# A change to a kernel

A Trainium2 kernel in raw Bass. Each change is traced through the code before it is run; then its result is given, and at the end why.

## The inputs

The reference program's inputs, by name, type and shape:

~~~text
L0_attn_x: float32 [4, 1024, 128]
L0_attn_log_A_real: float32 [128, 64]
L0_attn_A_imag: float32 [128, 64]
L0_attn_C_re: float32 [128, 64]
L0_attn_C_im: float32 [128, 64]
L0_attn_log_dt: float32 [128]
L0_attn_D: float32 [128]
L0_attn_ln_w: float32 [128]
L0_attn_ln_b: float32 [128]
L0_ffn_Wg: float32 [8, 128]
L0_ffn_W1: float32 [8, 341, 128]
L0_ffn_W2: float32 [8, 341, 128]
L0_ffn_W3: float32 [8, 128, 341]
L1_attn_W_query: float32 [128, 128]
L1_attn_W_key: float32 [128, 128]
L1_attn_W_value: float32 [128, 128]
L1_ffn_Wg: float32 [128, 8]
L1_ffn_bg: float32 [8]
L1_ffn_Wt: float32 [128, 1]
L1_ffn_bt: float32 [1]
L1_ffn_W1: float32 [8, 128, 512]
L1_ffn_b1: float32 [8, 512]
L1_ffn_W2: float32 [8, 512, 128]
L1_ffn_b2: float32 [8, 128]
~~~

## The kernel

This version passes the check below. Parts that the changes do not touch are left out, as marked.

~~~python
import math
from contextlib import ExitStack
import numpy as np
import concourse.bass as bass
from concourse import mybir
F32 = mybir.dt.float32
F32R = mybir.dt.float32r
ALU = mybir.AluOpType
ACT = mybir.ActivationFunctionType
AX = mybir.AxisListType
B, L, H = 4, 1024, 128
N = 64
P = 128
G = L // P
W = B * P
E = 8
HID0 = 341
J0 = -(-HID0 // P)
HID1 = 512
J1 = HID1 // P
LN_EPS = 1e-5
THRESHOLD = 0.125
T = G * B
NC = (2 * B * L - E) // W + E
WA, WC = 2 * HID0, 2 * HID0 + J0 * P
assert NC % 2 == 1
GW = 10
UN1 = E * J1
QKV, GATE1 = 2 * E * HID1, 2 * E * HID1 + 3 * P
STAGES = 4
SCALE = float(1.0 / np.sqrt(np.float32(H)))
LO = 32
LAGS = 2 * LO
HH = H // 2
CH = 16
KC = HH // CH
C = 512
CT = C // P
M = C // P
MAGIC = 1.5 * 2.0 ** 23
MAGIC_13 = 1.5 * 2.0 ** 10
TWO_PI = 6.283185
# ... lines 43 to 48 left out
    def __init__(self, sem):
        self.sem, self.n = sem, 0
    def mark(self, instruction):
        instruction.then_inc(self.sem, 1)
        self.n += 1
        return self.n
def program(nc, x, state_params, log_dt, skip, ln_w, ln_b, wg0, w0, lag_row,
            dft_fwd, dft_inv, wqkv, wg1, gate_bias, w1_1, b1, w2_1, b2, out):
    ctx = ExitStack()
    with ctx:
        def sb(name, shape, dt=F32):
            return ctx.enter_context(nc.sbuf_tensor(name, shape, dt))
        def sem(name):
            return ctx.enter_context(nc.semaphore(name))
        kernel_dram = nc.dram_tensor("kernel_dram", (H, LO, LO), F32).ap()
        gates_dram = nc.dram_tensor("gates_dram", (T, E, P), F32).ap()
        x_slots = nc.dram_tensor("x_slots", (NC * W, H), F32).ap()
        y_slots = nc.dram_tensor("y_slots", (NC * W, H), F32).ap()
        WCOLS = 2 * E * HID1 + 3 * P + GW + 6
        w_hi = sb("w_hi", [P, WCOLS], F32R)
        w_lo = sb("w_lo", [P, WCOLS], F32R)
        xn = sb("xn", [P, G, W])
        acc = sb("acc", [P, G, W])
        gate2 = sb("gate2", [P, 2, T])
        slot = sb("slot", [P, 2, T], mybir.dt.int32)
        expert_of = sb("expert_of", [P, NC], mybir.dt.int32)
        ident = sb("ident", [P, P])
        stats = sb("stats", [P, 2 * B, 6])
        eps = sb("eps", [P, 1])
        gates = sb("gates", [P, G * B, E])
# ... lines 79 to 84 left out
        mid = sb("mid", [P, 6, 2 * B])
        mid_mv = sb("mid_mv", [P, 2, B, 2])
        phase = ExitStack()
        def tmp(name, shape, dt=F32):
            return phase.enter_context(nc.sbuf_tensor(name, shape, dt))
# ... lines 90 to 99 left out
        before = tmp("before", [P, P])
# ... lines 101 to 106 left out
        slot_f = tmp("slot_f", [P, 2, T])
        expert_f = tmp("expert_f", [P, NC])
        kc = tmp("kc", [P, 2, 7, CH, LAGS])
        kg = tmp("kg", [P, 2, 4, CH, LO])
        k_out = tmp("k_out", [LO, 2, 2, CH, LO])
        tk = kc[:, 0].rearrange("p a b c -> p (a b c)")
        phase.close()
        phase = ExitStack()
        wraw = tmp("wraw", [P, 2, WC])
        xc = tmp("xc", [P, 2, 4, P])
        xct_hi = tmp("xct_hi", [P, 2, W], F32R)
        xct_lo = tmp("xct_lo", [P, 2, W], F32R)
        wc = tmp("wc", [P, 2, 2, WC], F32R)
        act = tmp("act", [P, 2, W])
        hid = tmp("hid", [P, J0, W])
        hid_hi = tmp("hid_hi", [P, J0, W], F32R)
        hid_lo = tmp("hid_lo", [P, J0, W], F32R)
        yo = tmp("yo", [P, 2, 4, P])
        phase.close()
        phase = ExitStack()
        fwd = tmp("fwd", [P, CT, 2, C])
        prod = tmp("prod", [P, 8, W])
        inv = tmp("inv", [P, M, 2, C])
        z = tmp("z", [P, M, 2, 2, W])
        khat = tmp("khat", [P, M, 4, P])
        xs = tmp("xs", [P, 2, W])
        xn1 = tmp("xn1", [P, 2, W])
        vec_rows = tmp("vec_rows", [P, 3, P])
        k_nat = z[:, 3, 0].rearrange("p a b -> p (a b)")
        k_t = z[:, 2, 0].rearrange("p a b -> p (a b)").rearrange("p (t h) -> p t h", h=P)
        phase.close()
        phase = ExitStack()
        xt1_hi = tmp("xt1_hi", [P, G, W], F32R)
        xt1_lo = tmp("xt1_lo", [P, G, W], F32R)
        attention = phase
        phase = ExitStack()
        q_hi = tmp("q_hi", [P, 2, L], F32R)
        q_lo = tmp("q_lo", [P, 2, L], F32R)
        k_hi = tmp("k_hi", [P, L], F32R)
        k_lo = tmp("k_lo", [P, L], F32R)
        v_hi = tmp("v_hi", [P, G, P], F32R)
        v_lo = tmp("v_lo", [P, G, P], F32R)
        prob = tmp("prob", [P, 2, L])
        pt_hi = tmp("pt_hi", [P, 2, G, 2 * P], F32R)
        pt_lo = tmp("pt_lo", [P, 2, G, 2 * P], F32R)
        sm = tmp("sm", [P, 2, 4])
        phase.close()
        phase = ExitStack()
        hid1 = tmp("hid1", [P, 4, W])
        hid1_hi = tmp("hid1_hi", [P, 4, W], F32R)
        hid1_lo = tmp("hid1_lo", [P, 4, W], F32R)
        gate_row1 = tmp("gate_row1", [P, 4, W])
        part1 = tmp("part1", [P, 2, W])
        final = tmp("final", [P, 2, W])
        phase.close()
        attention.close()
        lg, eq, k2, oh1, oh2, member, rank, count_a, count_b = (
            tk[:, i * T * E:(i + 1) * T * E].rearrange("p (t e) -> p t e", e=E) for i in range(9))
        m1, p1, m2, p2 = (tk[:, 9 * T * E + i * T:9 * T * E + (i + 1) * T] for i in range(4))
        ps = ctx.enter_context(nc.psum_tensor("ps", [P, 8, W], F32))
        x_in = [sem(f"x_in{g}") for g in range(G)]
        small_in = sem("small_in")
        stats_done = sem("stats_done")
        top2_done = sem("top2_done")
        gate2_done = sem("gate2_done")
        zeros_done = sem("zeros_done")
        zeros_out = sem("zeros_out")
        member_done = sem("member_done")
        counted = sem("counted")
        slots_done = sem("slots_done")
        scattered = sem("scattered")
        ident_done = sem("ident_done")
        pool_step = sem("pool_step")
        dve_step = sem("dve_step")
        trig_done = sem("trig_done")
        root_done = sem("root_done")
# ... lines 183 to 207 left out
        hid_lo_done = sem("hid_lo_done")
        chunk_done = sem("chunk_done")
        y_half_copied = sem("y_half_copied")
        y_copied = sem("y_copied")
        y_stored = [sem(f"y_stored{i}") for i in range(2)]
        first_in = sem("first_in")
        second_in = [sem(f"second_in{g}") for g in range(G)]
        kernel_in = sem("kernel_in")
        fwd_in = sem("fwd_in")
        inv_in = sem("inv_in")
        rows_in = sem("rows_in")
        biases_in = sem("biases_in")
# ... lines 220 to 233 left out
        y_done = sem("y_done")
        r_done = sem("r_done")
        mid_stats = sem("mid_stats")
        root1_done = sem("root1_done")
        norm1_done = sem("norm1_done")
        scaled_done = sem("scaled_done")
        xb_done = sem("xb_done")
        x1_done = sem("x1_done")
        mid_stats2 = sem("mid_stats2")
        root2_done = sem("root2_done")
        xn1_done = sem("xn1_done")
        xt1_done = sem("xt1_done")
# ... lines 246 to 284 left out
        block = ctx.enter_context(nc.Block())
        def all_chunks(engine, body):
            body(0, 0, 0)
            with engine.Fori(0, (NC - 3) // 2) as i:
                body(i * 2 + 1, i, 1)
                body(i * 2 + 2, i + 1, 0)
            body(NC - 2, (NC - 2) // 2, 1)
            body(NC - 1, (NC - 1) // 2, 0)
        is_first = lambda q: isinstance(q, int) and q == 0
        is_last = lambda q: isinstance(q, int) and q == NC - 1
        y_parts = ps[:, 4:6].rearrange("p a (t i c) -> p (a t) i c", t=2, i=2)
        width0 = lambda j: min(P, HID0 - j * P)
# ... lines 297 to 301 left out
        def qkv_piece(m):
            if m < 4:
                return 0, m
            b, i = divmod(m - 4, 6)
            return (b, 4 + i) if i < 2 else (b + 1, i - 2)
        def qkv_after(n):
            m = 4 + 6 * (n // G) + n % G - 1
            return m if 1 <= n % G <= 6 and m < 6 * B else None
        def qkv_dst(m, q, k, v):
            b, i = qkv_piece(m)
            half = slice((i % 2) * C, (i % 2 + 1) * C)
            return q[:, b % 2, half] if i < 2 else k[:, half] if i < 4 else v[:, 4 * (i - 4):4 * (i - 3)]
        def qkv_src(m):
            bank = ps[:, (7, 4, 5, 2)[m] if m < 4 else 7]
            return bank if qkv_piece(m)[1] < 4 else bank.rearrange("p (t e) -> p t e", t=4)
        def turned_dst(pt, n, a):
            return pt[:, n // 2 % 2, 4 * a:4 * a + 4, (n % 2) * P:(n % 2 + 1) * P]
        def turned_src(a):
            return ps[:, 4 + a].rearrange("p (t j) -> p t j", t=4)
        @block.sync
        def _(sp):
            for g in range(G):
                sp.dma_start(xn[:, g, :].rearrange("p (b h) -> p b h", b=B),
                             x[:, g * P:(g + 1) * P, :].rearrange("b p h -> p b h")).then_inc(x_in[g], 16)
            sp.dma_start(small[:], state_params).then_inc(small_in, 16)
# ... lines 327 to 332 left out
            blank = x_slots.rearrange("(p r) h -> p (r h)", p=P).rearrange("p (a w) -> p a w", w=W)
            blanks = [(a, min(a + 2, NC)) for a in range(0, NC, 2)]
            for n, (src, view, col, cols) in enumerate(pieces1):
                if n >= STAGES:
                    sp.wait_ge(w1_lo_done, n - STAGES + 1)
                sp.dma_start(view(wst1[:, n % STAGES, 0:cols]), src).then_inc(wst1_in[n % STAGES], 16)
                if n < len(blanks):
                    a, b_ = blanks[n]
# ... lines 341 to 344 left out
            def w_load(q, s):
                e = sp.value_load(expert_of[0:1, bass.ds(q, 1)], min_val=0, max_val=E - 1)
                sp.dma_start(wraw[:, s], w0[bass.ds(e, 1)].rearrange("a p w -> p (a w)")).then_inc(wraw_in[s], 16)
            sp.wait_ge(slots_done, 3)
            sp.wait_ge(w1_lo_done, len(pieces1))
            sp.wait_ge(zeros_out, 16 * -(-NC // 2))
            for q in range(2):
                w_load(q, q)
# ... lines 353 to 357 left out
                                 k_out[:, c % 2, half]).then_inc(k_stored[c % 2], 16)
            rows_of = lambda a, q: a[bass.ds(q * W, W)].rearrange("(p t) h -> p t h", t=4)
            def x_load(q, s):
                sp.dma_start(xc[:, s], rows_of(x_slots, q)).then_inc(xc_in[s], 16)
            sp.wait_ge(scattered, 16 * 2 * T)
            for q in range(2):
                x_load(q, q)
                sp.sem_inc(y_stored[q], 16)
            def y_store(q, s):
                sp.wait_ge(y_copied, q + 1)
                sp.dma_start(rows_of(y_slots, q), yo[:, s]).then_inc(y_stored[s], 16)
            def chunk_loads(q, k, s):
                if not (isinstance(q, int) and q + 2 >= NC):
                    sp.wait_ge(xct_done, q + 1)
                    x_load(q + 2, s)
                    sp.wait_ge(up_lo_done, q + 1)
                    sp.wait_ge(down_lo_done, q + 1)
                    w_load(q + 2, s)
                if not is_first(q):
                    y_store(q - 1, 1 - s)
            all_chunks(sp, chunk_loads)
            y_store(NC - 1, 0)
            sp.wait_ge(chunk_done, NC)
            for n in range(2):
                sp.wait_ge(k_stored[n], 16 * KC)
            sp.dma_start(k_nat, kernel_dram.rearrange("h m n -> h (m n)")).then_inc(kernel_in, 16)
            sp.dma_start(fwd[:], dft_fwd).then_inc(fwd_in, 16)
            sp.dma_start(vec_rows[:, 0], skip.partition_broadcast(P)).then_inc(rows_in, 16)
            sp.dma_start(vec_rows[:, 1], ln_w.partition_broadcast(P)).then_inc(rows_in, 16)
            sp.dma_start(vec_rows[:, 2], ln_b.partition_broadcast(P)).then_inc(rows_in, 16)
            sp.dma_start(inv[:], dft_inv).then_inc(inv_in, 16)
            for g in range(G):
                if g >= 2:
                    sp.wait_ge(x1_done, g - 1)
                sp.dma_start(xs[:, g % 2].rearrange("p (b h) -> p b h", b=B),
                             x[:, g * P:(g + 1) * P, :].rearrange("b p h -> p b h")).then_inc(xs_in[g % 2], 16)
            sp.wait_ge(gates1_copied, 1)
            sp.dma_start(gates_dram.rearrange("(a t) e p -> (t e) a p", a=2), gates_t).then_inc(gates_out, 16)
            sp.wait_ge(gates_out, 16)
            sp.wait_ge(up1_done, 1)
            sp.wait_ge(pv_copied, B * G // 2)
            def gate1_load(g, e):
                src = gates_dram[bass.ds(g * B, B), e, :].partition_broadcast(P)
                sp.dma_start(gate_row1[:, e % 4, :].rearrange("p (b t) -> p b t", b=B), src).then_inc(gate1_in[e % 4], 16)
            for e in range(4):
                gate1_load(0, e)
            def gate1_loads(g, last):
                for e in range(E):
                    sp.wait_ge(part1_done, g * E + e + 1)
                    if e < 4:
                        gate1_load(g, e + 4)
                    elif not last:
                        gate1_load(g + 1, e - 4)
                    if last and e < G - 1:
                        store(e)
            def store(g):
                sp.wait_ge(added_done, g + 1)
                sp.dma_start(out[:, g * P:(g + 1) * P, :].rearrange("b p h -> p b h"),
                             final[:, g % 2].rearrange("p (b h) -> p b h", b=B)).then_inc(stored[g % 2], 16)
# ... lines 417 to 423 left out
        def _(pool):
# ... lines 425 to 438 left out
            rows = lambda a, t: a[:, t // B, (t % B) * P:(t % B + 1) * P]
            pool.wait_ge(zeros_out, 16 * -(-NC // 2))
            pool.wait_ge(slots_done, 3)
            for t in range(T):
                for k in range(2):
                    nc.gpsimd.indirect_dma_start(x_slots, of_slots(k, t), rows(xn, t), None).then_inc(scattered, 16)
            def hidden_low(q, j):
                pool.wait_ge(hid_done, q * J0 + j + 1)
                f = width0(j)
                nc.gpsimd.tensor_tensor(hid_lo[0:f, j], hid[0:f, j], hid_hi[0:f, j].bitcast(F32),
                                        ALU.subtract).then_inc(hid_lo_done, 1)
            def up_low(q, s):
                pool.wait_ge(up_hi_done, q + 1)
                nc.gpsimd.tensor_tensor(wc[:, s, 1, 0:WA], wraw[:, s, 0:WA], wc[:, s, 0, 0:WA].bitcast(F32),
                                        ALU.subtract).then_inc(up_lo_done, 1)
            def chunk_low(q, k, s):
                hidden_low(q, 0)
                if not is_last(q):
                    up_low(q + 1, 1 - s)
                hidden_low(q, 1)
                hidden_low(q, 2)
            up_low(0, 0)
            all_chunks(pool, chunk_low)
            for n in range(2):
                pool.wait_ge(y_stored[n], 16 * (1 + (NC + 1 - n) // 2))
            for t in range(T):
                nc.gpsimd.indirect_dma_start(rows(acc, t), None, y_slots, of_slots(0, t)).then_inc(first_in, 16)
            pool.wait_ge(z_ready, M)
            def second_outputs(g):
                for t in range(g * B, (g + 1) * B):
                    nc.gpsimd.indirect_dma_start(rows(prod, t), None, y_slots, of_slots(1, t)).then_inc(second_in[g], 16)
            second_outputs(0)
            pool.wait_ge(rows_in, 48)
# ... lines 472 to 476 left out
            def skip_term(g):
                nc.gpsimd.tensor_tensor(for_batch(xn[:, g]), for_batch(xn[:, g]), row(0), ALU.mult).then_inc(skip_done, 1)
            skip_term(0)
            for g in range(G):
# ... lines 481 to 486 left out
                pool.wait_ge(norm1_done, g + 1)
                nc.gpsimd.tensor_tensor(for_batch(xn[:, g]), for_batch(xn[:, g]), row(1), ALU.mult).then_inc(scaled_done, 1)
            for n in range(B * G):
                pool.wait_ge(inverse_done, n + 1)
# ... lines 491 to 493 left out
        def _(act_e):
            copy = lambda dst, src: nc.scalar.activation(dst, src, ACT.Copy)
            w_next = [0]
            def weights(count):
                for n in range(w_next[0], min(w_next[0] + count, len(pieces1))):
                    _, _, col, cols = pieces1[n]
                    act_e.wait_ge(wst1_in[n % STAGES], 16 * (n // STAGES + 1))
                    copy(w_hi[:, col:col + cols], wst1[:, n % STAGES, 0:cols]).then_inc(w1_hi_done, 1)
                    w_next[0] = n + 1
# ... lines 503 to 519 left out
            def k_copy(c):
                for half in range(2):
                    act_e.wait_ge(k_mm_done, 2 * c + half + 1)
                    if c >= 2 and half == 0:
                        act_e.wait_ge(k_stored[c % 2], 32 * (c // 2))
                    copy(k_out[:, c % 2, half], ps[0:LO, 4 + 2 * (c % 2) + half].rearrange("p (a b) -> p a b", a=CH)).then_inc(k_copied, 1)
# ... lines 526 to 539 left out
            def up_high(q, k, s):
                act_e.wait_ge(wraw_in[s], (k + 1) * 16)
                copy(wc[:, s, 0, 0:WA], wraw[:, s, 0:WA]).then_inc(up_hi_done, 1)
            def down_high(q, s):
                if not (isinstance(q, int) and q < 2):
                    act_e.wait_ge(chunk_done, q - 1)
                copy(wc[:, s, 0, WA:WC], wraw[:, s, WA:WC]).then_inc(down_hi_done, 1)
            def input_high(q, s):
                act_e.wait_ge(xct_done, q + 1)
                copy(xct_hi[:, s], ps[:, 6]).then_inc(xct_hi_done, 1)
            def output_half(q, k, s):
                act_e.wait_ge(chunk_done, q + 1)
                act_e.wait_ge(y_stored[s], (k + 1) * 16)
                copy(yo[:, s], y_parts[:, :, 1]).then_inc(y_half_copied, 1)
            def chunk_act(q, k, s):
# ... lines 555 to 568 left out
            act_e.wait_ge(tables_done, 2 * KC)
            act_e.wait_ge(w1_lo_done, len(pieces1))
            up_high(0, 0, 0)
            down_high(0, 0)
            input_high(0, 0)
            all_chunks(act_e, chunk_act)
            output_half(NC - 1, (NC - 1) // 2, 0)
            act_e.wait_ge(k_t_done, 1)
            for a in range(2):
                copy(k_t[:, 4 * a:4 * a + 4], ps[:, a].rearrange("p (t h) -> p t h", t=4)).then_inc(k_t_copied, 1)
            for m in range(M):
                act_e.wait_ge(khat_mm, m + 1)
                copy(khat[:, m].rearrange("p (c r) h -> p r c h", c=2),
                     ps[:, 4 + m].rearrange("p (r c h) -> p r c h", r=2, c=2)).then_inc(khat_copied, 1)
            def root(i, signal, wait):
                act_e.wait_ge(*wait)
                nc.scalar.activation(mid[:, 2 * i, 0:B], mid_mv[:, i, :, 1], ACT.Sqrt, bias=eps[:]).then_inc(signal, 1)
            def high_part(g):
                act_e.wait_ge(xt1_done, g + 1)
                copy(xt1_hi[:, g], ps[:, 4 + g % 2]).then_inc(xt1_hi_done, 1)
            for g in range(G):
                root(0, root1_done, (mid_stats, g + 1))
                if g >= 1:
                    high_part(g - 1)
                root(1, root2_done, (mid_stats2, g + 1))
            high_part(G - 1)
            def qkv_high(m):
                act_e.wait_ge(qkv_mm, m + 1)
                copy(qkv_dst(m, q_hi, k_hi, v_hi), qkv_src(m)).then_inc(qkv_hi_done, 1)
            def turned_high(n):
                for a in range(2):
                    act_e.wait_ge(pt_done, 2 * n + a + 1)
                    copy(turned_dst(pt_hi, n, a), turned_src(a)).then_inc(pt_hi_done, 1)
            def softmax_exp(n):
                act_e.wait_ge(max_done, n + 1)
                nc.scalar.activation(prob[:, n % 2], ps[:, 2 * (n % 2):2 * (n % 2) + 2].rearrange("p a w -> p (a w)"), ACT.Exp,
                                     bias=sm[:, n % 2, 1:2], scale=SCALE, accum_out=sm[:, n % 2, 2:3]).then_inc(exp1_done, 1)
            def attended(k):
                act_e.wait_ge(pv_done, k + 1)
                b, t = divmod(2 * k, G)
                copy(acc[:, t:t + 2, b * P:(b + 1) * P], ps[:, 6, 0:2 * P].rearrange("p (t j) -> p t j", t=2)).then_inc(pv_copied, 1)
            for m in range(4):
                qkv_high(m)
            softmax_exp(0)
            softmax_exp(1)
            for n in range(B * G):
# ... lines 615 to 630 left out
            def hidden1(g):
                for u in range(UN1):
                    act_e.wait_ge(up1_done, g * UN1 + u + 1)
                    nc.scalar.activation(hid1[:, u % 4], ps[:, u % 4], ACT.Gelu_apprx_tanh, bias=b1_sb[:, u:u + 1])
                    nc.scalar.activation(hid1_hi[:, u % 4], ps[:, u % 4], ACT.Gelu_apprx_tanh,
                                         bias=b1_sb[:, u:u + 1]).then_inc(hid1_done, 1)
# ... lines 637 to 639 left out
        def _(dve):
# ... lines 641 to 644 left out
            K = lambda i: ks[:, i]
            a_im, c_re, c_im = small[:, 1], small[:, 2], small[:, 3]
            step.mark(nc.vector.memset(eps[:], LN_EPS))
            def inverse_root(r, var, t):
                v = step.mark(nc.vector.reciprocal(r, r))
                need(v)
                v = step.mark(tt(t, r, r, mul))
                need(v)
                v = step.mark(stt(t, var, LN_EPS, t, add, mul))
                need(v)
                v = step.mark(ts(t, t, -0.5, 1.5, mul, add))
                need(v)
                v = step.mark(tt(r, r, t, mul))
                need(v)
            def moments0(g, signal=False):
                dve.wait_ge(x_in[g], 16)
                for b in range(B):
                    st = (g % 2) * B + b
                    v = step.mark(nc.vector.bn_stats(stats[:, st], xn[:, g, b * P:(b + 1) * P]))
                need(v)
                for b in range(B):
                    last = nc.vector.bn_aggr(mv[:, g * B + b], stats[:, (g % 2) * B + b])
                if signal:
                    last.then_inc(stats_done, 1)
                else:
                    step.mark(last)
            def normalise0(half):
                t = slice(half * T // 2, (half + 1) * T // 2)
                dve.wait_ge(root_done, half + 1)
                inverse_root(rstd[:, t], mv[:, t, 1], newton[:, t])
                for g in range(half * G // 2, (half + 1) * G // 2):
                    for b in range(B):
                        t = g * B + b
                        v = nc.vector.tensor_scalar(xn[:, g, b * P:(b + 1) * P], xn[:, g, b * P:(b + 1) * P],
                                                    mv[:, t, 0:1], rstd[:, t:t + 1], sub, mul)
                    v.then_inc(xn_ready, 1)
# ... lines 681 to 690 left out
            X, NN, R, PP = pair(1), pair(5), pair(7), pair(9)
# ... lines 692 to 771 left out
            step.mark(nc.vector.tensor_copy(rank, before_in_tile))
            src, dst, d = count_a, count_b, 1
            while d < T:
                need(step.n)
                step.mark(nc.vector.tensor_copy(dst[:, 0:d], src[:, 0:d]))
                step.mark(tt(dst[:, d:], src[:, d:], src[:, :T - d], add))
                src, dst, d = dst, src, 2 * d
            need(step.n)
            v = step.mark(tt(dst, src, in_tile, sub))
            R_ = lambda i: route[:, i]
            step.mark(ts(R_(0), src[:, T - 1], 1.0 / W, (W - 1) / 2.0 / W, mul, add))
            need(step.n)
            step.mark(tt(rank, rank, dst, add))
# ... lines 785 to 803 left out
            v = step.mark(nc.vector.reduce_sum(slot_f[:, 1], oh2, AX.X))
            done = eq.rearrange("p t e -> p (t e)")[:, 0:NC * E].rearrange("p (q e) -> p q e", e=E)
            v2 = step.mark(tt(done, lagv[:, 0:NC].unsqueeze(2).broadcast_to((P, NC, E)),
                              R_(a).unsqueeze(1).broadcast_to((P, NC, E)), ALU.is_ge))
            need(v2)
            nc.vector.tensor_copy(slot[:, 0], slot_f[:, 0]).then_inc(slots_done, 1)
# ... lines 810 to 850 left out
            FH, FL, AR, CTR, CTI, NCTR = K(15), K(16), K(4), K(19), K(22), K(21)
# ... lines 852 to 894 left out
            def input_low(q, s):
                dve.wait_ge(xct_hi_done, q + 1)
                tt(xct_lo[:, s], ps[:, 6], xct_hi[:, s].bitcast(F32), sub).then_inc(xct_lo_done, 1)
            def down_low(q, s):
                dve.wait_ge(down_hi_done, q + 1)
                tt(wc[:, s, 1, WA:WC], wraw[:, s, WA:WC], wc[:, s, 0, WA:WC].bitcast(F32), sub).then_inc(down_lo_done, 1)
            def output(q, s):
                dve.wait_ge(y_half_copied, q + 1)
                tt(yo[:, s], yo[:, s], y_parts[:, :, 0], add).then_inc(y_copied, 1)
            def chunk_hidden(q, k, s):
                for j in range(J0):
                    f, r = width0(j), (s + j) % 2
                    dve.wait_ge(act_done, q * J0 + j + 1)
                    tt(hid[0:f, j], act[0:f, r], ps[0:f, 2 + r], mul)
                    tt(hid_hi[0:f, j], act[0:f, r], ps[0:f, 2 + r], mul).then_inc(hid_done, 1)
                    if j == 1:
                        if not is_first(q):
                            output(q - 1, 1 - s)
                        if not is_last(q):
                            input_low(q + 1, 1 - s)
                    if j == 2 and not is_last(q):
                        down_low(q + 1, 1 - s)
            dve.wait_ge(scattered, 16 * 2 * T)
            dve.wait_ge(k_copied, 2 * KC)
            down_low(0, 0)
            input_low(0, 0)
            all_chunks(dve, chunk_hidden)
            output(NC - 1, 0)
            dve.wait_ge(khat_copied, M)
            for half, (o_re, o_im) in enumerate(((sub, add), (add, sub))):
                m = slice(2 * half, 2 * half + 2)
                tt(khat[:, m, 2], khat[:, m, 2], khat[:, m, 1], o_re).then_inc(khat_ready, 1)
                tt(khat[:, m, 3], khat[:, m, 3], khat[:, m, 0], o_im).then_inc(khat_ready, 1)
            dve.wait_ge(khat_ready, 4)
            for m in range(M):
                X = lambda c, ri: ps[:, 4 * (m % 2) + 2 * c + ri].rearrange("p (b h) -> p b h", b=B)
                KH = lambda kind: khat[:, m, kind].unsqueeze(1).broadcast_to((P, B, P))
                wide3 = lambda a: a.rearrange("p (b h) -> p b h", b=B)
                Z = lambda c, ri: z[:, m, c, ri]
                T_ = lambda i: prod[:, i]
                dve.wait_ge(x_hat_done, m + 1)
                if m:
                    dve.wait_ge(z_ready, m)
                for dst, c, ri, kind in ((Z(0, 0), 0, 0, 0), (T_(0), 0, 1, 1), (Z(0, 1), 0, 0, 1), (T_(1), 0, 1, 0),
                                           (Z(1, 0), 0, 0, 2), (T_(2), 0, 1, 3), (Z(1, 1), 0, 0, 3), (T_(3), 0, 1, 2),
                                           (T_(4), 1, 0, 0), (T_(5), 1, 1, 1), (T_(6), 1, 0, 1), (T_(7), 1, 1, 0)):
                    v = tt(wide3(dst), X(c, ri), KH(kind), mul)
                v.then_inc(products_done, 1)
                dve.wait_ge(products_done, m + 1)
                tt(Z(0, 0), Z(0, 0), T_(0), sub)
                tt(Z(0, 1), Z(0, 1), T_(1), add)
                step.mark(tt(Z(1, 0), Z(1, 0), T_(2), sub))
                step.mark(tt(Z(1, 1), Z(1, 1), T_(3), add))
                step.mark(tt(T_(4), T_(4), T_(5), sub))
                v = step.mark(tt(T_(6), T_(6), T_(7), add))
                need(v)
                tt(Z(1, 0), Z(1, 0), T_(4), add)
                tt(Z(1, 1), Z(1, 1), T_(6), add).then_inc(z_ready, 1)
            def moments(src, i, signal):
                for b in range(B):
                    v = step.mark(nc.vector.bn_stats(stats[:, b], src[:, b * P:(b + 1) * P]))
                need(v)
                for b in range(B):
                    last = nc.vector.bn_aggr(mid_mv[:, i, b], stats[:, b])
                last.then_inc(signal, 1)
            def normalise(dst, src, i, signal):
                inverse_root(mid[:, 2 * i, 0:B], mid_mv[:, i, :, 1], mid[:, 2 * i + 1, 0:B])
                for b in range(B):
                    c = slice(b * P, (b + 1) * P)
                    last = ts(dst[:, c], src[:, c], mid_mv[:, i, b, 0:1], mid[:, 2 * i, b:b + 1], sub, mul)
                last.then_inc(signal, 1)
            def residual(g):
                dve.wait_ge(skip_done, g + 1)
                dve.wait_ge(y_done, g + 1)
                tt(xn[:, g], ps[:, g % 2], xn[:, g], add).then_inc(r_done, 1)
                dve.wait_ge(r_done, g + 1)
                moments(xn[:, g], 0, mid_stats)
            def first_norm(g):
                dve.wait_ge(root1_done, g + 1)
                normalise(xn[:, g], xn[:, g], 0, norm1_done)
            def layer0_sum(g):
                dve.wait_ge(xb_done, g + 1)
                if g == 0:
                    dve.wait_ge(first_in, 16 * T)
                dve.wait_ge(second_in[g], 16 * B)
                for k, y in enumerate((acc, prod)):
                    if k:
                        need(v)
                    for b in range(B):
                        c = slice(b * P, (b + 1) * P)
                        v = step.mark(stt(xs[:, g % 2, c], y[:, g, c], gate2[:, k, g * B + b:g * B + b + 1], xs[:, g % 2, c], mul, add))
                dve.wait_ge(scaled_done, g + 1)
                need(v)
                tt(xn[:, g], xn[:, g], xs[:, g % 2], add).then_inc(x1_done, 1)
                dve.wait_ge(x1_done, g + 1)
                moments(xn[:, g], 1, mid_stats2)
            def second_norm(g):
                dve.wait_ge(root2_done, g + 1)
                normalise(xn1[:, g % 2], xn[:, g], 1, xn1_done)
            def low1(g):
                dve.wait_ge(xt1_hi_done, g + 1)
                tt(xt1_lo[:, g], ps[:, 4 + g % 2], xt1_hi[:, g].bitcast(F32), sub).then_inc(xt1_lo_done, 1)
            for g in range(G):
                residual(g)
                if g >= 1:
                    second_norm(g - 1)
                first_norm(g)
                if g >= 1:
                    low1(g - 1)
                layer0_sum(g)
            second_norm(G - 1)
            low1(G - 1)
            def qkv_low(m):
                dve.wait_ge(qkv_hi_done, m + 1)
                tt(qkv_dst(m, q_lo, k_lo, v_lo), qkv_src(m), qkv_dst(m, q_hi, k_hi, v_hi).bitcast(F32), sub).then_inc(qkv_lo_done, 1)
            def row_max(n):
                s = n % 2
                dve.wait_ge(s_done, n + 1)
                v = step.mark(nc.vector.reduce_max(sm[:, s, 0:1], ps[:, 2 * s:2 * s + 2].rearrange("p a w -> p (a w)"), AX.X))
                need(v)
                ts(sm[:, s, 1:2], sm[:, s, 0:1], -SCALE, None, mul).then_inc(max_done, 1)
            def inverse_sum(n):
                s = n % 2
                dve.wait_ge(exp1_done, n + 1)
                nc.vector.reciprocal(sm[:, s, 3:4], sm[:, s, 2:3]).then_inc(inverse_done, 1)
                dve.wait_ge(inverse_done, n + 1)
                ts(prob[:, s, 0:C], prob[:, s, 0:C], sm[:, s, 3:4], None, mul).then_inc(prob_done[0], 1)
            def turned_low(n):
                for a in range(2):
                    dve.wait_ge(pt_hi_done, 2 * n + a + 1)
                    tt(turned_dst(pt_lo, n, a), turned_src(a), turned_dst(pt_hi, n, a).bitcast(F32), sub).then_inc(pt_lo_done, 1)
            gw, thr = gl[:, :, 0:E], gl[:, :, E:E + 1]
            per_token = lambda i: gs[:, i].unsqueeze(2).broadcast_to((P, T, E))
            def gate_logits():
                dve.wait_ge(biases_in, 48)
                dve.wait_ge(logits1_done, G)
                v = step.mark(tt(gl[:], ps[:, 6, 0:T * GW].rearrange("p (t e) -> p t e", e=GW),
                                 bias1[:].unsqueeze(1).broadcast_to((P, T, GW)), add))
                need(v)
                v = step.mark(nc.vector.reduce_max(gs[:, 0], gw, AX.X))
                need(v)
                tt(gw, gw, per_token(0), sub).then_inc(gate_soft, 1)
# ... lines 1037 to 1074 left out
            def weigh1(g, e):
                dve.wait_ge(gate1_in[e % 4], 16 * (2 * g + e // 4 + 1))
                dve.wait_ge(expert1_done, g * E + e + 1)
                stt(part1[:, e % 2], ps[:, 4 + e % 2], b2_sb[:, e:e + 1], gate_row1[:, e % 4], add, mul).then_inc(part1_done, 1)
            def join1(g, e):
                a = acc[:, bass.ds(g, 1), :].rearrange("p a w -> p (a w)")
                dve.wait_ge(part1_done, g * E + e + 1)
                if e:
                    dve.wait_ge(join1_done, g * E + e)
                tt(a, a, part1[:, e % 2], add).then_inc(join1_done, 1)
            def add_final(g):
                if g >= 2:
                    dve.wait_ge(stored[g % 2], 16 * (g // 2))
                dve.wait_ge(final_done, g + 1)
                tt(final[:, g % 2], ps[:, 6 + g % 2], xn[:, g], add).then_inc(added_done, 1)
            def hidden1(g, first=False, last=False):
                for u in range(UN1):
# ... lines 1092 to 1111 left out
        def _(pe):
            mm = nc.tensor.matmul
            def three(dst, a_hi, a_lo, b_hi, b_lo, first=True, last=True):
                mm(dst, a_lo, b_hi, start=first, stop=False)
                mm(dst, a_hi, b_lo, start=False, stop=False)
                return mm(dst, a_hi, b_hi, start=False, stop=last)
            pe.wait_ge(ident_done, 1)
            pe.wait_ge(small_in, 80)
            def logits(g):
                pe.wait_ge(xt_copied, g + 1)
                for b in range(B):
                    o = ps[:, 2, (g * B + b) * E:(g * B + b + 1) * E]
                    last = mm(o, xt[:, g % 2, b * P:(b + 1) * P], wg0_sb[:], start=True, stop=True)
                last.then_inc(logits_done, 1)
            for g in range(G):
                pe.wait_ge(xn_ready, g + 1)
                for b in range(B):
                    last = nc.tensor.transpose(ps[:, g % 2, b * P:(b + 1) * P], xn[:, g, b * P:(b + 1) * P], ident[:])
                last.then_inc(xt_done, 1)
                if g >= 1:
# ... lines 1132 to 1135 left out
            chosen = member.rearrange("p t e -> p (t e)")
            mm(ps[:, 3, 0:T * E], before[:], chosen, start=True, stop=True)
            mm(ps[:, 3, T * E:2 * T * E], ones[:], chosen, start=True, stop=True).then_inc(counted, 1)
            for c in range(KC):
                pe.wait_ge(tables_done, 2 * c + 2)
                if c >= 2:
                    pe.wait_ge(k_copied, 2 * c - 2)
                for half in range(2):
                    states = slice(half * N, (half + 1) * N)
                    for h in range(CH):
                        o = ps[0:LO, 4 + 2 * (c % 2) + half, h * LO:(h + 1) * LO]
                        mm(o, kg[states, c % 2, 0, h, :], kc[states, c % 2, 5, h, 0:LO], start=True, stop=False)
                        last = mm(o, kg[states, c % 2, 1, h, :], kc[states, c % 2, 6, h, 0:LO], start=False, stop=True)
                    last.then_inc(k_mm_done, 1)
            def turn_inputs(q, k, s):
                pe.wait_ge(xc_in[s], (k + 1) * 16)
                for t in range(4):
                    last = nc.tensor.transpose(ps[:, 6, t * P:(t + 1) * P], xc[:, s, t], ident[:])
                last.then_inc(xct_done, 1)
            def up(s, j):
                f, r = width0(j), (s + j) % 2
                for bank, col in ((r, 0), (2 + r, HID0)):
                    w = slice(col + j * P, col + j * P + f)
                    last = three(ps[0:f, bank], wc[:, s, 0, w], wc[:, s, 1, w], xct_hi[:, s], xct_lo[:, s])
                last.then_inc(up_done, 1)
            def down(q, s, j):
# ... lines 1162 to 1168 left out
                for t in range(4):
                    o = ps[:, 4 + t // 2, (t % 2) * 2 * P:(t % 2 + 1) * 2 * P].rearrange("p (i c) -> p i c", i=2)
                    mm(o, hid_lo[0:f, j, t * P:(t + 1) * P], w, start=(j == 0 and t % 2 == 0), stop=False)
                    last = mm(o, hid_hi[0:f, j, t * P:(t + 1) * P], w, start=False, stop=(j == J0 - 1 and t % 2 == 1))
                if j == J0 - 1:
                    last.then_inc(chunk_done, 1)
            def chunk_products(q, k, s):
                for j in range(J0):
# ... lines 1177 to 1193 left out
            up(0, 1)
            all_chunks(pe, chunk_products)
            pe.wait_ge(kernel_in, 16)
            for t in range(G):
                last = nc.tensor.transpose(ps[:, t // 4, (t % 4) * P:(t % 4 + 1) * P], k_nat[:, t * P:(t + 1) * P], ident[:])
            last.then_inc(k_t_done, 1)
            pe.wait_ge(k_t_copied, 2)
            pe.wait_ge(fwd_in, 16)
            pe.wait_ge(y_copied, NC)
            halves = k_t.rearrange("p (c t) h -> p t c h", c=2)
            for m in range(M):
                for part_ in range(2):
                    for t in range(CT):
                        last = mm(ps[:, 4 + m, part_ * 2 * P:(part_ + 1) * 2 * P], fwd[:, t, part_, m * P:(m + 1) * P],
                                  halves[:, t], start=(t == 0), stop=(t == CT - 1))
                last.then_inc(khat_mm, 1)
            for m in range(M):
# ... lines 1211 to 1214 left out
                for c in range(2):
                    for part_ in range(2):
                        for t in range(CT):
                            last = mm(ps[:, 4 * (m % 2) + 2 * c + part_], fwd[:, t, part_, m * P:(m + 1) * P],
                                      xn[:, c * CT + t], start=(t == 0), stop=(t == CT - 1))
                last.then_inc(x_hat_done, 1)
            def logits1(g):
                pe.wait_ge(xt1_lo_done, g + 1)
                for b in range(B):
                    c = slice(b * P, (b + 1) * P)
                    o = ps[:, 6, (g * B + b) * GW:(g * B + b + 1) * GW]
                    w = slice(GATE1, GATE1 + GW)
                    last = three(o, xt1_hi[:, g, c], xt1_lo[:, g, c], w_hi[:, w], w_lo[:, w])
                last.then_inc(logits1_done, 1)
            def turn1(g):
                pe.wait_ge(xn1_done, g + 1)
                for b in range(B):
                    last = nc.tensor.transpose(ps[:, 4 + g % 2, b * P:(b + 1) * P], xn1[:, g % 2, b * P:(b + 1) * P], ident[:])
                last.then_inc(xt1_done, 1)
            pe.wait_ge(z_ready, M)
            pe.wait_ge(inv_in, 16)
            for g in range(G):
                c, t = divmod(g, CT)
                if g >= 2:
                    pe.wait_ge(r_done, g - 1)
                for m in range(M):
                    for part_ in range(2):
                        last = mm(ps[:, g % 2], inv[:, m, part_, t * P:(t + 1) * P], z[:, m, c, part_],
                                  start=(m == 0 and part_ == 0), stop=(m == M - 1 and part_ == 1))
                last.then_inc(y_done, 1)
                if g >= 1:
                    if g >= 2:
                        logits1(g - 2)
                    turn1(g - 1)
            logits1(G - 2)
            turn1(G - 1)
            logits1(G - 1)
            def qkv(m):
                b, i = qkv_piece(m)
                if m >= 4:
                    pe.wait_ge(qkv_lo_done, m)
                src = qkv_src(m)
                cols = slice(b * P, (b + 1) * P)
                if i < 4:
                    w = slice(QKV + (i // 2) * P, QKV + (i // 2 + 1) * P)
                    gr = slice(4 * (i % 2), 4 * (i % 2) + 4)
                    last = three(src.rearrange("p (t j) -> p t j", t=4), w_hi[:, w], w_lo[:, w],
                                 xt1_hi[:, gr, cols], xt1_lo[:, gr, cols])
                else:
                    w = slice(QKV + 2 * P, QKV + 3 * P)
                    for t in range(4):
                        gr = 4 * (i - 4) + t
                        last = three(src[:, t], xt1_hi[:, gr, cols], xt1_lo[:, gr, cols], w_hi[:, w], w_lo[:, w])
                last.then_inc(qkv_mm, 1)
            def scores(n):
                b, jt = divmod(n, G)
                pe.wait_ge(qkv_lo_done, 4 + 6 * b if jt >= 4 or b == 0 else 3 + 6 * b)
                if n >= 2:
                    pe.wait_ge(exp1_done, n - 1)
                j = slice(jt * P, (jt + 1) * P)
                for a in range(2):
                    i = slice(a * C, (a + 1) * C)
                    last = three(ps[:, 2 * (n % 2) + a], k_hi[:, j], k_lo[:, j], q_hi[:, b % 2, i], q_lo[:, b % 2, i])
                last.then_inc(s_done, 1)
            def turn_probabilities(n):
                for a in range(2):
                    pe.wait_ge(prob_done[a], n + 1)
                    if n >= 1:
                        pe.wait_ge(pt_lo_done, 2 * n - 1 + a)
                    for t in range(4):
                        last = nc.tensor.transpose(ps[:, 4 + a, t * P:(t + 1) * P],
                                                   prob[:, n % 2, (4 * a + t) * P:(4 * a + t + 1) * P], ident[:])
                    last.then_inc(pt_done, 1)
            def attend(k, half):
                pe.wait_ge(pt_lo_done, 4 * k + 4)
                pe.wait_ge(qkv_lo_done, 4 + 6 * (2 * k // G) + 1 + half)
                if k and half == 0:
                    pe.wait_ge(pv_copied, k)
                for t in range(4 * half, 4 * half + 4):
                    last = three(ps[:, 6, 0:2 * P], v_hi[:, t], v_lo[:, t], pt_hi[:, k % 2, t], pt_lo[:, k % 2, t],
                                 first=(t == 0), last=(t == G - 1))
                if half:
                    last.then_inc(pv_done, 1)
# ... lines 1298 to 1322 left out
            def up1(g, u):
                xh, xl = (t[:, bass.ds(g, 1), :].rearrange("p a w -> p (a w)") for t in (xt1_hi, xt1_lo))
                w = slice(u * P, (u + 1) * P)
                three(ps[:, u % 4], w_hi[:, w], w_lo[:, w], xh, xl).then_inc(up1_done, 1)
            def down1(g, u):
                e, j = divmod(u, J1)
                pe.wait_ge(hid1_lo_done, g * UN1 + u + 1)
                w = slice(E * HID1 + u * P, E * HID1 + (u + 1) * P)
                last = three(ps[:, 4 + e % 2], w_hi[:, w], w_lo[:, w], hid1_hi[:, u % 4], hid1_lo[:, u % 4],
                             first=(j == 0), last=(j == J1 - 1))
                if j == J1 - 1:
                    last.then_inc(expert1_done, 1)
            def turn_out(g):
                if g >= 2:
                    pe.wait_ge(added_done, g - 1)
                for b in range(B):
                    last = nc.tensor.transpose(ps[:, 6 + g % 2, b * P:(b + 1) * P], acc[:, g, b * P:(b + 1) * P], ident[:])
                last.then_inc(final_done, 1)
            def experts1(g, last):
                for u in range(UN1):
                    if u + 3 < UN1 or not last:
                        up1(g + (u + 3) // UN1, (u + 3) % UN1)
                    down1(g, u)
                    if last and u % J1 == 0 and u // J1 >= 1:
                        pe.wait_ge(join1_done, (u // J1) * E)
                        turn_out(u // J1 - 1)
# ... lines 1349 to 1358 left out
def kernel(**inputs):
    from concourse import bacc
    from concourse.bass_utils import run_bass_kernel_spmd
    nc = bacc.Bacc("TRN2", target_bir_lowering=False, num_devices=1)
    arrays = layout({k: np.asarray(v) for k, v in inputs.items()})
    aps = {n: nc.dram_tensor(n, a.shape, F32, kind="ExternalInput").ap() for n, a in arrays.items()}
    out = nc.dram_tensor("out", (B, L, H), F32, kind="ExternalOutput").ap()
    program(nc, out=out, **aps)
    return run_bass_kernel_spmd(nc, [arrays], core_ids=[0]).results[0]["out"]
def layout(a):
    def by_state(p):
        return p.reshape(2, HH, N).transpose(0, 2, 1).reshape(P, HH)
    freq = np.concatenate([np.arange(0, C, 2), np.arange(1, C, 2)]) + 0.5
    angle = 2 * np.pi * np.outer(np.arange(C), freq) / (2 * C)
    dft = np.stack([np.cos(angle), -np.sin(angle)]).astype(np.float32)
    fwd = dft.reshape(2, CT, P, C).transpose(2, 1, 0, 3)
    inv = dft.transpose(0, 2, 1).reshape(2, M, P, C).transpose(2, 1, 0, 3)
    d = dict(
        x=a["L0_attn_x"],
# ... lines 1378 to 1384 left out
        lag_row=np.concatenate([np.arange(LO), LO * np.arange(LO), E - np.arange(E)]).astype(np.float32),
        dft_fwd=fwd, dft_inv=inv,
        wqkv=np.stack([a["L1_attn_W_query"], a["L1_attn_W_key"], a["L1_attn_W_value"]], 1),
        wg1=np.pad(np.concatenate([a["L1_ffn_Wg"], a["L1_ffn_Wt"]], 1), ((0, 0), (0, GW - E - 1))),
# ... lines 1389 to 1396 left out
~~~

## The check

Each version is built for the chip and then run in the instruction-level simulator with its race detector on. The run must end, and the outputs must be finite and agree with the reference within bounds. A version can fail by a data race, a semaphore race, a deadlock, NaN or inf, wrong values, a read of memory that it has not written, or a refusal by the build. The simulator fills memory that was never written with NaN and refuses most reads of bytes that still belong to an earlier tile. The race detector takes semaphore waits and drains, with what follows from them, as order. Queue order serves between TensorE's matmuls and transposes, except in the row-tile case below; on another engine it does not order a compute instruction's write after an earlier compute instruction's read, whatever the distance. It also counts as data races, when nothing orders them, two engines on one PSUM bank and 32-partition quadrant, reads included; two matmuls from different row tiles of one tiling mode into one bank and quadrant; and two Pool instructions in which different Q7 cores both read or both write the same 16 partitions, the cores being counted from each operand's start partition. A wait on an engine's compute instruction covers its earlier compute instructions. Most reads of SBUF or PSUM bytes last written under another tensor's name are refused, padding included.

## Change 1, to the kernel above

~~~diff
--- before.py
+++ after.py
@@ -124,31 +124,29 @@
         yo = tmp("yo", [P, 2, 4, P])
         phase.close()
         phase = ExitStack()
-        fwd = tmp("fwd", [P, CT, 2, C])
-        prod = tmp("prod", [P, 8, W])
         inv = tmp("inv", [P, M, 2, C])
-        z = tmp("z", [P, M, 2, 2, W])
         khat = tmp("khat", [P, M, 4, P])
         xs = tmp("xs", [P, 2, W])
         xn1 = tmp("xn1", [P, 2, W])
+        z = tmp("z", [P, M, 2, 2, W])
+        fwd = tmp("fwd", [P, CT, 2, C])
+        prod = tmp("prod", [P, 8, W])
         vec_rows = tmp("vec_rows", [P, 3, P])
-        k_nat = z[:, 3, 0].rearrange("p a b -> p (a b)")
-        k_t = z[:, 2, 0].rearrange("p a b -> p (a b)").rearrange("p (t h) -> p t h", h=P)
+        k_nat = prod[:, 0:2].rearrange("p a b -> p (a b)")
+        k_t = prod[:, 2:4].rearrange("p a b -> p (a b)").rearrange("p (t h) -> p t h", h=P)
         phase.close()
         phase = ExitStack()
-        xt1_hi = tmp("xt1_hi", [P, G, W], F32R)
-        xt1_lo = tmp("xt1_lo", [P, G, W], F32R)
-        attention = phase
-        phase = ExitStack()
+        pt_hi = tmp("pt_hi", [P, 2, G, 2 * P], F32R)
+        pt_lo = tmp("pt_lo", [P, 2, G, 2 * P], F32R)
         q_hi = tmp("q_hi", [P, 2, L], F32R)
         q_lo = tmp("q_lo", [P, 2, L], F32R)
         k_hi = tmp("k_hi", [P, L], F32R)
         k_lo = tmp("k_lo", [P, L], F32R)
         v_hi = tmp("v_hi", [P, G, P], F32R)
         v_lo = tmp("v_lo", [P, G, P], F32R)
+        xt1_hi = tmp("xt1_hi", [P, G, W], F32R)
+        xt1_lo = tmp("xt1_lo", [P, G, W], F32R)
         prob = tmp("prob", [P, 2, L])
-        pt_hi = tmp("pt_hi", [P, 2, G, 2 * P], F32R)
-        pt_lo = tmp("pt_lo", [P, 2, G, 2 * P], F32R)
         sm = tmp("sm", [P, 2, 4])
         phase.close()
         phase = ExitStack()
@@ -159,7 +157,6 @@
         part1 = tmp("part1", [P, 2, W])
         final = tmp("final", [P, 2, W])
         phase.close()
-        attention.close()
         lg, eq, k2, oh1, oh2, member, rank, count_a, count_b = (
             tk[:, i * T * E:(i + 1) * T * E].rearrange("p (t e) -> p t e", e=E) for i in range(9))
         m1, p1, m2, p2 = (tk[:, 9 * T * E + i * T:9 * T * E + (i + 1) * T] for i in range(4))
@@ -375,17 +372,17 @@
                     w_load(q + 2, s)
                 if not is_first(q):
                     y_store(q - 1, 1 - s)
-            all_chunks(sp, chunk_loads)
-            y_store(NC - 1, 0)
-            sp.wait_ge(chunk_done, NC)
             for n in range(2):
                 sp.wait_ge(k_stored[n], 16 * KC)
             sp.dma_start(k_nat, kernel_dram.rearrange("h m n -> h (m n)")).then_inc(kernel_in, 16)
             sp.dma_start(fwd[:], dft_fwd).then_inc(fwd_in, 16)
+            all_chunks(sp, chunk_loads)
+            y_store(NC - 1, 0)
+            sp.wait_ge(chunk_done, NC)
+            sp.dma_start(inv[:], dft_inv).then_inc(inv_in, 16)
             sp.dma_start(vec_rows[:, 0], skip.partition_broadcast(P)).then_inc(rows_in, 16)
             sp.dma_start(vec_rows[:, 1], ln_w.partition_broadcast(P)).then_inc(rows_in, 16)
             sp.dma_start(vec_rows[:, 2], ln_b.partition_broadcast(P)).then_inc(rows_in, 16)
-            sp.dma_start(inv[:], dft_inv).then_inc(inv_in, 16)
             for g in range(G):
                 if g >= 2:
                     sp.wait_ge(x1_done, g - 1)
@@ -586,12 +583,13 @@
             def high_part(g):
                 act_e.wait_ge(xt1_done, g + 1)
                 copy(xt1_hi[:, g], ps[:, 4 + g % 2]).then_inc(xt1_hi_done, 1)
-            for g in range(G):
-                root(0, root1_done, (mid_stats, g + 1))
-                if g >= 1:
-                    high_part(g - 1)
-                root(1, root2_done, (mid_stats2, g + 1))
-            high_part(G - 1)
+            for i in range(G + 2):
+                if i >= 2:
+                    high_part(i - 2)
+                if i < G:
+                    root(0, root1_done, (mid_stats, i + 1))
+                if 1 <= i <= G:
+                    root(1, root2_done, (mid_stats2, i))
             def qkv_high(m):
                 act_e.wait_ge(qkv_mm, m + 1)
                 copy(qkv_dst(m, q_hi, k_hi, v_hi), qkv_src(m)).then_inc(qkv_hi_done, 1)
@@ -952,10 +950,10 @@
                 tt(Z(1, 1), Z(1, 1), T_(6), add).then_inc(z_ready, 1)
             def moments(src, i, signal):
                 for b in range(B):
-                    v = step.mark(nc.vector.bn_stats(stats[:, b], src[:, b * P:(b + 1) * P]))
+                    v = step.mark(nc.vector.bn_stats(stats[:, i * B + b], src[:, b * P:(b + 1) * P]))
                 need(v)
                 for b in range(B):
-                    last = nc.vector.bn_aggr(mid_mv[:, i, b], stats[:, b])
+                    last = nc.vector.bn_aggr(mid_mv[:, i, b], stats[:, i * B + b])
                 last.then_inc(signal, 1)
             def normalise(dst, src, i, signal):
                 inverse_root(mid[:, 2 * i, 0:B], mid_mv[:, i, :, 1], mid[:, 2 * i + 1, 0:B])
@@ -966,7 +964,7 @@
             def residual(g):
                 dve.wait_ge(skip_done, g + 1)
                 dve.wait_ge(y_done, g + 1)
-                tt(xn[:, g], ps[:, g % 2], xn[:, g], add).then_inc(r_done, 1)
+                tt(xn[:, g], ps[:, g % 4], xn[:, g], add).then_inc(r_done, 1)
                 dve.wait_ge(r_done, g + 1)
                 moments(xn[:, g], 0, mid_stats)
             def first_norm(g):
@@ -994,16 +992,17 @@
             def low1(g):
                 dve.wait_ge(xt1_hi_done, g + 1)
                 tt(xt1_lo[:, g], ps[:, 4 + g % 2], xt1_hi[:, g].bitcast(F32), sub).then_inc(xt1_lo_done, 1)
-            for g in range(G):
-                residual(g)
-                if g >= 1:
-                    second_norm(g - 1)
-                first_norm(g)
-                if g >= 1:
-                    low1(g - 1)
-                layer0_sum(g)
-            second_norm(G - 1)
-            low1(G - 1)
+            for i in range(G + 2):
+                if i < G:
+                    residual(i)
+                if i >= 2:
+                    low1(i - 2)
+                if 1 <= i <= G:
+                    layer0_sum(i - 1)
+                if i < G:
+                    first_norm(i)
+                if 1 <= i <= G:
+                    second_norm(i - 1)
             def qkv_low(m):
                 dve.wait_ge(qkv_hi_done, m + 1)
                 tt(qkv_dst(m, q_lo, k_lo, v_lo), qkv_src(m), qkv_dst(m, q_hi, k_hi, v_hi).bitcast(F32), sub).then_inc(qkv_lo_done, 1)
@@ -1233,22 +1232,24 @@
                 last.then_inc(xt1_done, 1)
             pe.wait_ge(z_ready, M)
             pe.wait_ge(inv_in, 16)
-            for g in range(G):
+            def positions(g):
                 c, t = divmod(g, CT)
-                if g >= 2:
-                    pe.wait_ge(r_done, g - 1)
+                if g >= 4:
+                    pe.wait_ge(r_done, g - 3)
                 for m in range(M):
                     for part_ in range(2):
-                        last = mm(ps[:, g % 2], inv[:, m, part_, t * P:(t + 1) * P], z[:, m, c, part_],
+                        last = mm(ps[:, g % 4], inv[:, m, part_, t * P:(t + 1) * P], z[:, m, c, part_],
                                   start=(m == 0 and part_ == 0), stop=(m == M - 1 and part_ == 1))
                 last.then_inc(y_done, 1)
-                if g >= 1:
-                    if g >= 2:
-                        logits1(g - 2)
-                    turn1(g - 1)
-            logits1(G - 2)
-            turn1(G - 1)
-            logits1(G - 1)
+            positions(0)
+            positions(1)
+            for i in range(G + 3):
+                if 2 <= i < G + 2:
+                    turn1(i - 2)
+                if i + 2 < G:
+                    positions(i + 2)
+                if i >= 3:
+                    logits1(i - 3)
             def qkv(m):
                 b, i = qkv_piece(m)
                 if m >= 4:
~~~

### Trace

1. The diff, in order.
   - The spectral phase is reordered to inv, khat, xs, xn1, z, fwd, prod, vec_rows. `k_nat` and `k_t` become views of prod.
   - The attention phase puts pt first and xt1 after v. `attention.close()` goes, so hid1 starts at the phase base.
   - SP issues the kernel and fwd loads before the chunks, and inv before vec_rows after them.
   - ACT's root and high_part loop is skewed over `G + 2` trips.
   - `moments` uses stats `i * B + b`.
   - `residual` reads bank `g % 4`.
   - DVE's loop is skewed, and PE gets `positions`, with banks 0 to 3 and `r_done, g - 3`.

2. Byte map from the phase base.
   - Chunk phase: wraw 0-8528, xc to 12640, xct_hi to 16736, xct_lo to 20832, wc to 37888, act to 41984, hid to 48128, hid_hi to 54272, hid_lo to 60416, yo to 64512.
   - New spectral phase: inv 0-16384, khat to 24576, xs to 28672, xn1 to 32768, z to 65536, fwd to 81920, prod to 98304, vec_rows to 99840.
   - Its total is unchanged. Attention's is also unchanged, at 106496 plus sm.

3. Does the early load hit live bytes? fwd and prod start at 65536, above yo's end, so no chunk buffer is touched. In the table phase kc and kg reach there. SP first waits `k_stored[n], 16 * KC` = 64 on each (2 values of c, 2 halves, 16). That implies k_copied, then PE's table reads. SP already waited w1_lo_done, slots_done and zeros_out. The stores do not depend on the chunks, so no cycle arises.

4. k_nat is `prod[:, 0:2]`, 1024 columns, matching 32*32. k_t is 8 x 128. PE reads both before x_hat, and DVE's first `T_` write waits x_hat_done 1, so they are no longer needed. Name and bytes agree.

5. inv over wraw, xc and xct_hi, and xs over wc, are loaded after `sp.wait_ge(chunk_done, NC)`. PE's final down follows every conversion semaphore. khat over xct_lo and wc is written by ACT after khat_mm, a later PE completion. These overlaps have an order.

6. What orders z against yo? `z[:, 3]` is 57344-65536 and yo is 60416-64512. The last two stores read yo: q = 21 (slot 1) and q = 22 (slot 0), each issued after `sp.wait_ge(y_copied, q + 1)`. DVE writes z[:, 3] after x_hat_done 4. PE waits kernel_in, k_t_copied, fwd_in and `y_copied, NC`; y_copied says that yo was written, not that the store has read it. ACT's last `y_stored[0]` wait is (11 + 1) * 16 = 192, covering q up to 20; for slot 1 it is 176, covering q = 19. Only Pool waits 208 and 192, and its next semaphore, first_in, is read in layer0_sum, after z.

7. Did the old text have that order? Old z was 49152-81920, so z[:, 1] lay over yo. There `kernel_in` and `fwd_in` belonged to DMAs issued on SP's queue after `y_store(NC - 1, 0)`. The Trainium skill says of one queue on one SDMA engine that when a later descriptor completes, an earlier one has finished reading. Both are 128-partition transfers over all 16 engines, so PE's kernel_in wait carried the end of yo's reads. The diff issues both loads before `all_chunks`. The first load after the last store is now inv, and `pe.wait_ge(inv_in, 16)` comes after `z_ready, M`. That link is gone. The omitted PE lines in the x_hat loop are not shown; no printed wait restores it.

8. Attention overlaps. xt1_hi is on fwd, read for the last time before z_ready. xt1_lo[g] lies exactly on prod[g]; low1(i-2) follows layer0_sum(i-2), whose `need(v)` closed the reads. q, k and v sit on z, after all positions. prob covers vec_rows, whose Pool reads precede scaled_done.

9. hid1, hid1_hi, hid1_lo and gate_row1 now cover pt (0-32768). gate_row1 waits `pv_copied, B * G // 2`. ACT's hid1 writes follow its attended copies in program order, as far as the printed part shows, and those wait pv_done. part1 and final lie on q_hi, dead by then. xt1 at 65536 is clear of final's end, 40960.

10. Skewed loops.
    - PE trip 2: turn1(0) needs second_norm(0) in DVE trip 1, which needs y_done 2; positions 0 to 3 are already issued. positions(4) waits r_done 1.
    - Middle trip 5: turn1(3), positions(7) with r_done 4, logits1(2).
    - Last trip 10: logits1(7).
    - ACT trip 5: high_part(3), root0(5), root1(4); DVE trip 5: residual(5), low1(3), layer0_sum(4), first_norm(5), second_norm(4). The orders agree.
    - layer0_sum(4) needs x1_done through xs for g = 4, that is x1_done 3, reached in trip 3.

11. Buffers of that loop. turn1(g) reuses bank 4 + g%2 after logits1(g-2) waited low1(g-2). Bank g%4 is guarded by residual(g-4). xn1 for g is written after low1(g-1). Stats halves and mid_mv are closed by root1_done, root2_done and the r_done and x1_done waits.

12. Weighing. The pipeline, PSUM banks and new views hold. The one access without a printed order is DVE's z[:, 3] write against the last two yo stores, whose former cover was the position of the kernel and fwd loads. It would be a data race between a DMA read and a DVE write. Doubt remains over the omitted PE lines, and over whether the detector treats queue-carried read completion as order. The expected failure is B.

Verdict before the run: it fails with a data race (chance of passing: 46 in 100).

### Result

The version failed with a data race.

~~~text
RaceCondition: Single-core race (core 0)
WRITE(z) without proper synchronization with prior op READ(yo) that updates y_stored0 to 208, but this WRITE only waited on y_stored0 >= 192. The prior op is SDMA packets on HWDGE queue of SP (qSPDynamicHW) engines 0,1,2,3,4,5,6,7,8,9,10,11,12,13,14,15 (#124 on engine 0).
Prior Instruction I-277 :  SP DMACopy wait:S[y_copied]>=23 out=[dt.float32@y_slots_set+1441792:[[512, 128], [1, 512]]] in=[dt.float32@yo_set:[[1024, 128], [1, 512]]] queue=qSPDynamicHW mode=Copy oob_is_err=True cce_op=AluOpType.bypass single_packet=False ant_dge_precooked=True  update:S[y_stored0]+=16
Current Instruction I-2390 : DVE TensorTensor out=[dt.float32@z_set+6656:[[8192, 128], [1, 512]]] in=[dt.float32@ps_set+2048:[[4096, 128], [1, 512]], dt.float32@khat_set+1664:[[2048, 128], [0, 4], [1, 128]]] op=AluOpType.mult 
~~~

## Trying a fix

Step 6 of the trace found this fault. I-277 is the q = 22 store from `yo` slot 0, which brings y_stored0 to 208; I-2390 is Z(0, 1) of m = 3, element 6656, covered only to 192. Slot 1 gets the same cure, at 192.

~~~diff
--- before.py
+++ after.py
@@ -925,4 +925,6 @@
                 tt(khat[:, m, 3], khat[:, m, 3], khat[:, m, 0], o_im).then_inc(khat_ready, 1)
             dve.wait_ge(khat_ready, 4)
+            for n in range(2):
+                dve.wait_ge(y_stored[n], 16 * (1 + (NC + 1 - n) // 2))
             for m in range(M):
                 X = lambda c, ri: ps[:, 4 * (m % 2) + 2 * c + ri].rearrange("p (b h) -> p b h", b=B)
~~~

With NC = 23 the new waits ask for 208 and 192, the final counts that Pool already waits for, so both last reads of `yo` end before DVE writes any `z`. The stores need only y_copied, which DVE has signalled by then, so no cycle arises. No space changes. The early loads ran without a report; the skewed loop and the attention overlaps have not been reached, and the left-out Pool and PE lines are the main doubt. Chance of passing: 83 in 100.

The patched version passed the check.

The pass confirms that waits for 208 and 192 cure the fault, and that the skewed loop and the attention overlaps hold in the check; the patched version was not run on a chip. Only m = 3 writes over `yo`, so waiting before the loop also holds m = 0 to 2 behind the last stores, which they do not need. Waits inside the loop at m = 3 would also do. The slot 1 wait was not tested alone.

## Why change 1 failed

The rule that decides the case is that a semaphore for data copied into a buffer does not show that a DMA has finished reading it. Before the change the protection came from one queue: by the Trainium skill's DMA page, a completed later descriptor on an SDMA engine's queue means that the earlier ones have finished reading. The kernel and fwd loads stood behind the last store, and PE waited for both.

A chip has nothing ordering the read either, so y_slots could receive z's values, though much PE work lies between (not run).

The trace in hindsight. The trace's verdict was right. Steps 6 and 7 decided it, and both hold: the first found the overlap and the waits that fall short, the second found the cover that the loads' old place gave. The result settles the first doubt of step 12 as far as this write goes: the left-out PE lines add no order. On the second, the pass of the kernel before the change is consistent with queue-carried read completion counting as order. Steps 7, 9 and 12 leaned partly on left-out lines, and each said so. The message does not name slot 1; the n = 1 wait covers it. The patched version's pass agrees with steps 8 to 11 on the rest of the change.

To carry over. When DMA loads are moved ahead of earlier stores on one queue, check whether a wait on those loads was what proved that the stores had finished reading bytes that are later overwritten.
